# A change to a kernel

A Trainium2 kernel in raw Bass for eight cores. Each change is traced through the code before it is run; then its result is given, and at the end why.

## The inputs

From the reference program:

~~~python
kernel_name = 'mk_dlrm_tower_d1_rec_r8_a5f686'
~~~

The reference program's inputs, by name, type and shape, before any split over the cores:

~~~text
dense_ctx: float32 [512, 16]
ids: int32 [512, 64]
tbl_0: float32 [125000, 16]
tbl_1: float32 [1250, 16]
tbl_2: float32 [12500, 16]
tbl_3: float32 [1000, 16]
tbl_4: float32 [125000, 16]
tbl_5: float32 [1250, 16]
tbl_6: float32 [1000, 16]
tbl_7: float32 [125000, 16]
tbl_8: float32 [12500, 16]
tbl_9: float32 [125000, 16]
tbl_10: float32 [1000, 16]
tbl_11: float32 [12500, 16]
tbl_12: float32 [125000, 16]
tbl_13: float32 [1000, 16]
tbl_14: float32 [1000, 16]
tbl_15: float32 [12500, 16]
tbl_16: float32 [1000, 16]
tbl_17: float32 [125000, 16]
tbl_18: float32 [1250, 16]
tbl_19: float32 [1000, 16]
tbl_20: float32 [125000, 16]
tbl_21: float32 [125000, 16]
tbl_22: float32 [1000, 16]
tbl_23: float32 [1250, 16]
tbl_24: float32 [12500, 16]
tbl_25: float32 [125000, 16]
tbl_26: float32 [1000, 16]
tbl_27: float32 [125000, 16]
tbl_28: float32 [1000, 16]
tbl_29: float32 [125000, 16]
tbl_30: float32 [1250, 16]
tbl_31: float32 [1250, 16]
tbl_32: float32 [1250, 16]
tbl_33: float32 [125000, 16]
tbl_34: float32 [125000, 16]
tbl_35: float32 [125000, 16]
tbl_36: float32 [1000, 16]
tbl_37: float32 [12500, 16]
tbl_38: float32 [12500, 16]
tbl_39: float32 [12500, 16]
tbl_40: float32 [12500, 16]
tbl_41: float32 [1250, 16]
tbl_42: float32 [1250, 16]
tbl_43: float32 [1250, 16]
tbl_44: float32 [1000, 16]
tbl_45: float32 [1250, 16]
tbl_46: float32 [1000, 16]
tbl_47: float32 [1000, 16]
tbl_48: float32 [12500, 16]
tbl_49: float32 [1000, 16]
tbl_50: float32 [1250, 16]
tbl_51: float32 [1000, 16]
tbl_52: float32 [1000, 16]
tbl_53: float32 [1000, 16]
tbl_54: float32 [1250, 16]
tbl_55: float32 [1000, 16]
tbl_56: float32 [12500, 16]
tbl_57: float32 [1250, 16]
tbl_58: float32 [1000, 16]
tbl_59: float32 [12500, 16]
tbl_60: float32 [1250, 16]
tbl_61: float32 [1250, 16]
tbl_62: float32 [12500, 16]
tbl_63: float32 [12500, 16]
W_top1: float32 [400, 512]
b_top1: float32 [512]
W_top2: float32 [512, 256]
b_top2: float32 [256]
W_top3: float32 [256, 1]
L0_rec_W0: float32 [128, 4096]
L0_rec_b0: float32 [128]
L0_rec_W1: float32 [128, 8192]
L0_rec_b1: float32 [128]
L0_rec_W2: float32 [128, 8192]
L0_rec_b2: float32 [128]
~~~

## The kernel

This version passes the check below. Parts that the changes do not touch are left out, as marked.

~~~python
from contextlib import ExitStack
import concourse.bass as bass
from concourse import mybir
ALU = mybir.AluOpType
ACT = mybir.ActivationFunctionType
AX = mybir.AxisListType
F32 = mybir.dt.float32
I32 = mybir.dt.int32
U32 = mybir.dt.uint32
FR = mybir.dt.float32r
P = 128
CORES = 8
BATCH, FIELDS, EMBED, MAPS = 512 // CORES, 64, 16, 128
HID1, HID2 = 512, 256
KH1, KH2 = HID1 // P, HID2 // P
SAMPLES = 16
NBLOCKS = BATCH // SAMPLES
COLS = SAMPLES * EMBED
LOOKUPS = SAMPLES // 2
CHUNKS = 2
NCHUNKS = NBLOCKS * CHUNKS
CHUNK_SAMPLES = P // EMBED
BANK = 512
HT, FT = 16, 8
NI0, NJ = FIELDS // HT, FIELDS // FT
HALF = P // 2
PAIR = "pair"
# ... lines 28 to 32 left out
N_SECOND = sum(i != PAIR for i, _ in L1_TILES)
NGROUPS = len(L1_GROUPS)
RING = 3
GROUP_COLS = 4 * COLS
QUAD = BANK // MAPS
QUADS = FIELDS // QUAD
NQUADS = NCHUNKS * QUADS
BLOCK_QUADS = CHUNKS * QUADS
Z_BANKS = 5
WHOLE_QUADS = QUADS
POOL_QUADS = [1, 3, 6, 8, 11, 13]
POOL_QUADS_AT = {0: [], 1: [7, 10, 13], NCHUNKS - 1: [1, 3, 5, 7, 9]}
SCALED = 3
L1_AT = [[16, 18, 20, 22, 24], [13, 16, 19, 22, 25], [8, 12, 16, 20, 24]]
PRODUCT_AHEAD = 4
X1_AFTER, X0T_AFTER = 2, 4
FINISH_AT, GRAM_AT = 3, (6, 9)
RAW_PIECES, SPLIT_SLICES = 4, 8
SLICE = FIELDS * MAPS // SPLIT_SLICES
class Group:
    def __init__(self, c, x):
        self.c, self.x, self.tiles, self.n = c, x, L1_GROUPS[x], c * NGROUPS + x
        self.buf = self.n % RING
        self.first, self.last = x == 0, x == NGROUPS - 1
GROUPS = [Group(c, x) for c in range(NBLOCKS) for x in range(NGROUPS)]
GROUP_AT = {(g.c - 1) * BLOCK_QUADS + L1_AT[g.c - 1][g.x]: g for g in GROUPS if g.c}
PRODUCT_AT = {at - PRODUCT_AHEAD: g for at, g in GROUP_AT.items()}
X1_AT = {(c - 1) * BLOCK_QUADS + L1_AT[c - 1][-1] + X1_AFTER: c for c in range(1, NBLOCKS)}
X0T_AT = {(c - 1) * BLOCK_QUADS + L1_AT[c - 1][-1] + X0T_AFTER: c for c in range(1, NBLOCKS)}
def chunk_of(n):
    return n // QUADS
def first_field(n):
    return n % QUADS * QUAD
def by_pool(n):
    return n % QUADS in POOL_QUADS_AT.get(chunk_of(n), POOL_QUADS)
def pool_quads(end):
    return sum(by_pool(n) for n in range(end))
def dve_terms(end):
    return QUAD * (end - pool_quads(end))
# ... lines 72 to 78 left out
def taken_at(n):
    return pool_steps(n) + 1
def pool_quad(at):
    return next(n for n in range(NQUADS) if by_pool(n) and pool_quads(n) == at)
SET = 32
SIDE = P // SET
NSETS = BATCH // SET
L3_STEPS = FIELDS // SIDE
PIECES = 4
X0_BANKS = [("h", 0), ("f", 0), ("f", 2), ("f", 4), ("f", 6), ("h", 2)]
X0_ASKED = [3, 4, 5, 6, 6]
WARM_UP = 42
def dlrm_tower(nc, ins, out):
    with ExitStack() as ctx:
        def sb(name, shape, dt=F32):
            return ctx.enter_context(nc.sbuf_tensor(name, shape, dt))
        def ps(name, shape):
            return ctx.enter_context(nc.psum_tensor(name, shape, F32))
        def sem(name):
            return ctx.enter_context(nc.semaphore(name))
        w0 = sb("w0", [P, len(L1_TILES), P])
        w1_high = sb("w1_high", [P, FIELDS * MAPS], FR)
        w1_low = sb("w1_low", [P, FIELDS * MAPS], FR)
        w2 = sb("w2", [P, FIELDS, MAPS])
        w1_raw = w2[:, :, :].rearrange("p f o -> p (f o)")
        consts = sb("consts", [P, P + SET + 2 + 2 + KH2 + CHUNK_SAMPLES])
        ident, fold = consts[:, 0:P], consts[:, P:P + SET]
        pair_mask, bias02 = consts[:, P + SET:P + SET + 2], consts[:, P + SET + 2:P + SET + 4]
        wt3 = consts[:, P + SET + 4:P + SET + 4 + KH2]
        sample_mask = consts[:, P + SET + 4 + KH2:]
        bias1 = sb("bias1", [P, 2, MAPS])
        bias3_sum = sb("bias3_sum", [P, 1])
        ids = sb("ids", [P, NBLOCKS * LOOKUPS + 1], I32)
        table_rows = sb("table_rows", [P, NBLOCKS * LOOKUPS], I32)
        emb = sb("emb", [P, NBLOCKS * LOOKUPS, EMBED])
        x0f = sb("x0f", [P, NJ * COLS])
        x0h = sb("x0h", [P, NI0 * COLS])
        x0t = sb("x0t", [P, 2, CHUNKS, FIELDS])
        x0d = sb("x0d", [P, 2, CHUNKS, 2, FIELDS])
        prod = sb("prod", [P, RING, GROUP_COLS])
        w0_second = prod[:, :, :].rearrange("p r n -> p (r n)")[:, 0:N_SECOND * P].rearrange("p (n o) -> p n o", o=P)
        x1 = sb("x1", [P, COLS])
        x1_high = sb("x1_high", [P, 2, COLS], FR)
        x1_low = sb("x1_low", [P, 2, COLS], FR)
        scaled = sb("scaled", [P, SCALED, BANK])
        sums_dve = sb("sums_dve", [P, 2, 2, MAPS])
        sums_pool = sb("sums_pool", [P, 2, BANK])
        x2t = sb("x2t", [P, NCHUNKS, MAPS])
        gram = sb("gram", [P, FIELDS, BATCH])
        early = gram[:, :, :].rearrange("p f b -> p (f b)")
        sel_h = early[:, 0:2 * NI0 * P]
        sel_f = early[:, 2 * NI0 * P:2 * (NI0 + NJ) * P]
        part3 = sb("part3", [P, NSETS, MAPS])
        sums = sb("sums", [P, 3, BATCH])
        hid1 = sb("hid1", [P, KH1 * BATCH])
        hid2 = sb("hid2", [P, KH2 * BATCH])
        y = sb("y", [1, BATCH])
        dense = sb("dense", [EMBED + 1, BATCH])
# ... lines 137 to 139 left out
        x0h_dram = [nc.dram_tensor(f"x0h_dram{c}", (HT, NI0, COLS), F32, kind="Internal").ap() for c in range(NBLOCKS)]
        x0f_dram = [nc.dram_tensor(f"x0f_dram{c}", (FT, NJ, COLS), F32, kind="Internal").ap() for c in range(NBLOCKS)]
        l1_ps = ps("l1_ps", [P, BANK])
        z_ps = ps("z_ps", [P, Z_BANKS, BANK])
        g_ps = ps("g_ps", [P, 2, BANK])
        x0_ps = [z_ps[:, n, :] for n in range(Z_BANKS)] + [g_ps[:, 0, :]]
        t_ps = g_ps[:, 1, :]
        sum2_ps, hid1_ps = z_ps[:, 3, 0:BATCH], z_ps[:, 4, 0:KH1 * BATCH]
        l3_ps = [l1_ps[:, 0:MAPS], z_ps[:, 0, 0:MAPS]]
        sum3_ps, hid2_ps, y_ps = z_ps[:, 1, 0:BATCH], z_ps[:, 2, 0:KH2 * BATCH], z_ps[0:1, 3, 0:BATCH]
        last_gram_ps = [g_ps[:, 0, 0:P], g_ps[:, 1, 0:P], z_ps[:, 1, 0:P], z_ps[:, 2, 0:P]]
        ids_in, consts_in, bias1_in, rows_ready = sem("ids_in"), sem("consts_in"), sem("bias1_in"), sem("rows_ready")
        w0_in, mlp_in = sem("w0_in"), sem("mlp_in")
        raw_in = [sem(f"raw_in{n}") for n in range(RAW_PIECES)]
        w2_in = [sem(f"w2_in{n}") for n in range(PIECES)]
        w0_folded, w_high_ready, w_low_ready = sem("w0_folded"), sem("w_high_ready"), sem("w_low_ready")
        gathered = [sem(f"gathered{c}") for c in range(NBLOCKS)]
        x0_stored = [sem(f"x0_stored{c}") for c in range(NBLOCKS)]
        x0h_in = [sem(f"x0h_in{half}") for half in range(2)]
        x0f_in = [sem(f"x0f_in{half}") for half in range(2)]
        sel_h_ready, sel_f_ready, x0_spread, x0_copied = sem("sel_h_ready"), sem("sel_f_ready"), sem("x0_spread"), sem("x0_copied")
        x0t_filled, x0t_ready, x0d_ready = sem("x0t_filled"), sem("x0t_ready"), sem("x0d_ready")
        prod_ready, prod_used = sem("prod_ready"), sem("prod_used")
        x1_ready, x1_high_ready, x1_low_ready, sum1_done = sem("x1_ready"), sem("x1_high_ready"), sem("x1_low_ready"), sem("sum1_done")
        quad_done, dve_summed = sem("quad_done"), sem("dve_summed")
        scaled_ready, pool_summed = sem("scaled_ready"), sem("pool_summed")
        chunk_summed, x2_ready = sem("chunk_summed"), sem("x2_ready")
        gram_ps_done, gram_copied, gram_by_dve = sem("gram_ps_done"), sem("gram_copied"), sem("gram_by_dve")
        l3_filled, part3_ready, sum3_filled, sum3_done = sem("l3_filled"), sem("part3_ready"), sem("sum3_filled"), sem("sum3_done")
        sum2_filled, sum2_done = sem("sum2_filled"), sem("sum2_done")
        mlp_filled, mlp_ready, bias_ready, out_written = sem("mlp_filled"), sem("mlp_ready"), sem("bias_ready"), sem("out_written")
        block = ctx.enter_context(nc.Block())
        def lookups(c):
            return slice(c * LOOKUPS, (c + 1) * LOOKUPS)
        def samples(c):
            return slice(c * SAMPLES, (c + 1) * SAMPLES)
        def x0_tiles(n):
            kind, first = X0_BANKS[n]
            return (x0h if kind == "h" else x0f)[:, first * COLS:(first + 2) * COLS]
        def weight_slice(w, n):
            return w[:, n * SLICE:(n + 1) * SLICE]
        def quad_weights(w, n):
            return w[:, first_field(n) * MAPS:(first_field(n) + QUAD) * MAPS]
        def quad_bank(n):
            return z_ps[:, n % Z_BANKS, :]
# ... lines 185 to 187 left out
        def gram_of(k):
            return gram[:, :, k * CHUNK_SAMPLES:(k + 1) * CHUNK_SAMPLES].rearrange("h f (u v a) -> h v u a f", u=2, a=2)
# ... lines 190 to 194 left out
        def _(pool):
            def gather(c, q):
                nc.gpsimd.indirect_dma_start(
                    out=emb[:, q, :], out_offset=None, in_=ins["table"],
                    in_offset=bass.IndirectOffsetOnAxis(ap=table_rows[:, q:q + 1].bitcast(U32), axis=0)
                ).then_inc(gathered[c], 16)
            def weights_low(n):
                pool.wait_ge(w_high_ready, n + 1)
                nc.gpsimd.tensor_tensor(weight_slice(w1_low, n), weight_slice(w1_raw, n), weight_slice(w1_high, n).bitcast(F32),
                                        ALU.subtract).then_inc(w_low_ready, 1)
            pool.wait_ge(rows_ready, 1)
            for q in range(LOOKUPS):
                gather(0, q)
            pool.wait_ge(prod_ready, 1)
            for q in range(LOOKUPS, 2 * LOOKUPS):
                gather(1, q)
            for n in range(SPLIT_SLICES):
                weights_low(n)
            ahead = {QUADS + 2 * q: (2, 2 * LOOKUPS + q) for q in range(LOOKUPS)}
            ahead |= {BLOCK_QUADS + 2 * q: (3, 3 * LOOKUPS + q) for q in range(LOOKUPS)}
            steps = 0
            for n in range(NQUADS):
                if n in ahead:
                    pool.wait_ge(dve_summed, dve_terms(n))
                    gather(*ahead[n])
                k, at = chunk_of(n), pool_quads(n)
                place, last = at - pool_quads(k * QUADS), pool_quads((k + 1) * QUADS) - 1
                if not by_pool(n) or place == 0:
                    continue
                total = sums_pool[:, k % 2, :]
                if place > 1:
                    pool.wait_ge(pool_summed, steps)
                elif k >= 2:
                    pool.wait_ge(x2_ready, k - 1)
                pool.wait_ge(scaled_ready, at + 1)
                nc.gpsimd.tensor_tensor(total, total if place > 1 else scaled[:, (at - 1) % SCALED, :], scaled[:, at % SCALED, :],
                                        ALU.add).then_inc(pool_summed, 1)
                steps += 1
                if at == last:
                    for half in (2 * MAPS, MAPS):
                        pool.wait_ge(pool_summed, steps)
                        nc.gpsimd.tensor_tensor(total[:, 0:half], total[:, 0:half], total[:, half:2 * half], ALU.add).then_inc(pool_summed, 1)
                        steps += 1
        @block.sync
        def _(sp):
            sp.dma_start(ids[:, :], ins["ids"]).then_inc(ids_in, 16)
            sp.dma_start(consts[:, :], ins["consts"]).then_inc(consts_in, 16)
            sp.dma_start(w0[:, :, :], ins["w0_first"]).then_inc(w0_in, 16)
            sp.dma_start(w0_second, ins["w0_second"]).then_inc(w0_in, 16)
            def load_raw(n):
                fields = slice(n * FIELDS // RAW_PIECES, (n + 1) * FIELDS // RAW_PIECES)
                sp.dma_start(w2[:, fields, :], ins["w1"][:, fields, :]).then_inc(raw_in[n], 16)
            def store_x0(c):
                half = COLS // 2
                sp.wait_ge(gathered[c], 16 * LOOKUPS)
                for s in range(2):
                    rows = emb[s * FIELDS:(s + 1) * FIELDS, lookups(c), :].rearrange("f q d -> f (q d)")
                    for to in (x0h_dram[c], x0f_dram[c]):
                        sp.dma_start(to[:, :, s * half:(s + 1) * half].rearrange("r n k -> n r k"), rows).then_inc(x0_stored[c], 16)
            def spread_x0h(c, half):
                tiles, rows = NI0 // 2, x0h_dram[c]
                sp.dma_start(x0h[:, half * tiles * COLS:(half + 1) * tiles * COLS],
                             bass.AP(rows.tensor, rows.offset + half * tiles * COLS, [[NI0 * COLS, HT], [0, FT], [1, tiles * COLS]])
                             ).then_inc(x0h_in[half], 16)
            def spread_x0f(c, half):
                tiles, rows = NJ // 2, x0f_dram[c]
                sp.dma_start(x0f[:, half * tiles * COLS:(half + 1) * tiles * COLS],
                             bass.AP(rows.tensor, rows.offset + half * tiles * COLS, [[0, HT], [NJ * COLS, FT], [1, tiles * COLS]])
                             ).then_inc(x0f_in[half], 16)
            def spread_x0(c):
                sp.wait_ge(prod_ready, c * NGROUPS)
                sp.wait_ge(x0_stored[c], 16 * 4)
                spread_x0h(c, 0)
                spread_x0f(c, 0)
                spread_x0f(c, 1)
                spread_x0h(c, 1)
            load_raw(0)
            sp.dma_start(bias1[:, :, :], ins["bias1"]).then_inc(bias1_in, 16)
            sp.wait_ge(gathered[0], 16 * LOOKUPS)
            for n in range(1, RAW_PIECES):
                load_raw(n)
            store_x0(1)
            spread_x0(1)
            sp.wait_ge(w_low_ready, SPLIT_SLICES)
            sp.wait_ge(quad_done, WHOLE_QUADS)
            for n in range(PIECES):
                fields = slice(n * FIELDS // PIECES, (n + 1) * FIELDS // PIECES)
                sp.dma_start(w2[:, fields, :], ins["w2"][:, fields, :]).then_inc(w2_in[n], 16)
            store_x0(2)
            spread_x0(2)
            store_x0(3)
            spread_x0(3)
            sp.dma_start(dense[:, :], ins["dense"]).then_inc(mlp_in, 16)
            sp.dma_start(bias2[:, :], ins["bias2"]).then_inc(mlp_in, 16)
            sp.wait_ge(prod_ready, NBLOCKS * NGROUPS)
            sp.dma_start(wt1[:, 0:3, :], ins["wt1"].rearrange("(k p) n -> p k n", p=P)).then_inc(mlp_in, 16)
            sp.dma_start(wt1[0:EMBED + 1, 3, :], ins["wt1_dense"]).then_inc(mlp_in, 16)
            sp.dma_start(wt2, ins["wt2"].rearrange("(k p) n -> p k n", p=P)).then_inc(mlp_in, 16)
            sp.wait_ge(mlp_ready, 3)
            sp.dma_start(out.rearrange("b a -> a b"), y[0:1, :]).then_inc(out_written, 16)
            sp.wait_ge(out_written, 16)
        @block.vector
        def _(dve):
            dve.wait_ge(ids_in, 16)
            nc.vector.tensor_tensor(table_rows[:, :], ids[:, 0:NBLOCKS * LOOKUPS],
                                    ids[:, NBLOCKS * LOOKUPS:].to_broadcast([P, NBLOCKS * LOOKUPS]), ALU.add).then_inc(rows_ready, 1)
            dve.wait_ge(consts_in, 16)
            nc.vector.tensor_copy(sel_h.rearrange("p (n r) -> p n r", r=FT), ident.unsqueeze(2).to_broadcast([P, P, FT])).then_inc(sel_h_ready, 1)
            dve.wait_ge(w0_in, 16 * 2)
            n = 0
            for at, (i, j) in enumerate(L1_TILES):
                if i != PAIR:
                    rows = slice(HALF if j == 2 * i else 0, P)
                    nc.vector.tensor_tensor(w0[rows, at, :], w0[rows, at, :], w0_second[rows, n, :], ALU.add).then_inc(w0_folded, 1)
                    n += 1
            x0h_tiles = x0h[:, :].rearrange("p (n k) -> p n k", k=COLS)
            x0f_tiles = x0f[:, :].rearrange("p (n k) -> p n k", k=COLS)
            def to(g, rows, first, count):
                return prod[rows, g.buf, first * COLS:(first + count) * COLS].rearrange("p (n k) -> p n k", k=COLS)
            def product(g):
# ... lines 315 to 332 left out
                for s, (kind, i) in enumerate(g.tiles):
                    if kind == PAIR:
                        for rows, e in ((slice(HALF, P), i), (slice(0, HALF), i + 1)):
                            made = nc.vector.tensor_tensor(prod[rows, g.buf, s * COLS:(s + 1) * COLS], x0h_tiles[HALF:P, e, :],
                                                           x0f_tiles[HALF:P, 2 * e + 1, :], ALU.mult)
                made.then_inc(prod_ready, 1)
            def low_x1(c):
                dve.wait_ge(x1_high_ready, c + 1)
                if c >= 2:
                    dve.wait_ge(quad_done, (c - 1) * BLOCK_QUADS)
                nc.vector.tensor_tensor(x1_low[:, c % 2, :], x1[:, :], x1_high[:, c % 2, :].bitcast(F32), ALU.subtract).then_inc(x1_low_ready, 1)
                nc.vector.tensor_reduce(sums[:, 0, samples(c)], x1[:, :].rearrange("p (b d) -> p b d", d=EMBED), AX.X, ALU.add).then_inc(sum1_done, 1)
            def sum_quad(n):
                k = chunk_of(n)
                first = dve_terms(k * QUADS)
                if n % BLOCK_QUADS == 0:
                    dve.wait_ge(x0t_ready, n // BLOCK_QUADS + 1)
                if n % QUADS == 0 and k >= 2:
                    dve.wait_ge(x2_ready, k - 1)
                dve.wait_ge(quad_done, n + 1)
                for f in range(QUAD):
                    term = dve_terms(n) + f
                    total = sums_dve[:, k % 2, f % 2, :]
                    if term >= first + 2:
                        dve.wait_ge(dve_summed, term - 1)
                    nc.vector.scalar_tensor_tensor(total, quad_bank(n)[:, f * MAPS:(f + 1) * MAPS], scale_of(n, f),
                                                   total if term >= first + 2 else bias1[:, f, :], ALU.mult, ALU.add).then_inc(dve_summed, 1)
            def finish_x2(k):
                dve.wait_ge(dve_summed, all_terms(k))
                both = sums_dve[:, k % 2, 0, :], sums_dve[:, k % 2, 1, :]
                if all_steps(k) == all_steps(k - 1):
                    nc.vector.tensor_tensor(x2t[:, k, :], *both, ALU.add).then_inc(x2_ready, 1)
                    return
                nc.vector.tensor_tensor(both[0], *both, ALU.add).then_inc(chunk_summed, 1)
                dve.wait_ge(pool_summed, all_steps(k))
                dve.wait_ge(chunk_summed, sum(all_steps(e) > all_steps(e - 1) for e in range(k + 1)))
                nc.vector.tensor_tensor(x2t[:, k, :], both[0], sums_pool[:, k % 2, 0:MAPS], ALU.add).then_inc(x2_ready, 1)
            for g in GROUPS[:NGROUPS]:
                product(g)
            low_x1(0)
            dve.wait_ge(bias1_in, 16)
            for n in range(NQUADS):
                if not by_pool(n):
# ... lines 376 to 383 left out
            finish_x2(k)
            dve.wait_ge(gram_ps_done, 2 * k + 1)
            for r in (2, 3):
                nc.vector.tensor_copy(gram_of(k)[:, r % 2, r // 2], last_gram_ps[r].rearrange("h (a f) -> h a f", f=FIELDS)).then_inc(gram_by_dve, 1)
        @block.scalar
        def _(act):
            act.wait_ge(consts_in, 16)
            nc.scalar.activation(sel_f.rearrange("p (n h f) -> p n h f", h=HT, f=FT),
                                 ident.rearrange("p (n f) -> p n f", f=FT).unsqueeze(2).to_broadcast([P, 2 * NJ, HT, FT]),
                                 ACT.Copy).then_inc(sel_f_ready, 1)
            def weights_high(n):
                if n % (SPLIT_SLICES // RAW_PIECES) == 0:
                    act.wait_ge(raw_in[n * RAW_PIECES // SPLIT_SLICES], 16)
                nc.scalar.activation(weight_slice(w1_high, n), weight_slice(w1_raw, n), ACT.Copy).then_inc(w_high_ready, 1)
            def turned_x0(c):
                act.wait_ge(x0t_filled, c + 1)
                if c >= 2:
                    act.wait_ge(dve_summed, dve_terms((c - 1) * BLOCK_QUADS))
                    act.wait_ge(gram_ps_done, 2 * CHUNKS * (c - 1))
                turned = t_ps[:, 0:P].rearrange("p (s f) -> p s f", f=FIELDS)
                nc.scalar.activation(x0t[:, c % 2, :, :], turned, ACT.Copy).then_inc(x0t_ready, 1)
                for a in range(2):
                    made = nc.scalar.mul(x0d[:, c % 2, :, a, :], turned, pair_mask[:, a:a + 1])
                made.then_inc(x0d_ready, 1)
            def store_x1(c):
                act.wait_ge(prod_used, (c + 1) * NGROUPS)
                if c == 1:
                    act.wait_ge(quad_done, WHOLE_QUADS)
                if c:
                    act.wait_ge(x1_low_ready, c)
                    act.wait_ge(sum1_done, c)
                nc.scalar.activation(x1[:, :], l1_ps[:, 0:COLS], ACT.Identity, bias=bias02[:, 0:1]).then_inc(x1_ready, 1)
                act.wait_ge(x1_ready, c + 1)
                if c >= 2:
                    act.wait_ge(quad_done, (c - 1) * BLOCK_QUADS)
                nc.scalar.activation(x1_high[:, c % 2, :], x1[:, :], ACT.Copy).then_inc(x1_high_ready, 1)
            def scale_quad(n):
                at = pool_quads(n)
                if at >= SCALED:
                    old = pool_quad(at - SCALED)
                    act.wait_ge(pool_summed, taken_at(old))
                act.wait_ge(x0t_ready, n // BLOCK_QUADS + 1)
                act.wait_ge(quad_done, n + 1)
                for f in range(QUAD):
                    made = nc.scalar.mul(scaled[:, at % SCALED, f * MAPS:(f + 1) * MAPS], quad_bank(n)[:, f * MAPS:(f + 1) * MAPS], scale_of(n, f))
                made.then_inc(scaled_ready, 1)
            def store_gram(k):
                act.wait_ge(gram_ps_done, 2 * k + 2)
                for b in range(2):
                    nc.scalar.activation(gram_of(k)[:, b], g_ps[:, b, 0:2 * P].rearrange("h (u a f) -> h u a f", u=2, f=FIELDS),
                                         ACT.Copy).then_inc(gram_copied, 1)
            def store_part3(t):
                act.wait_ge(l3_filled, t + 1)
                nc.scalar.activation(part3[:, t, :], l3_ps[t], ACT.Copy).then_inc(part3_ready, 1)
            for n in range(len(X0_BANKS)):
                act.wait_ge(x0_spread, n + 1)
                nc.scalar.activation(x0_tiles(n), x0_ps[n], ACT.Copy).then_inc(x0_copied, 1)
            turned_x0(0)
            nc.scalar.mul(bias3_sum[:, :], bias02[:, 1:2], float(EMBED)).then_inc(bias_ready, 1)
            act.wait_ge(bias_ready, 1)
            for n in range(SPLIT_SLICES // 2):
                weights_high(n)
            store_x1(0)
            for n in range(SPLIT_SLICES // 2, SPLIT_SLICES):
                weights_high(n)
            for n in range(NQUADS):
                if by_pool(n):
                    scale_quad(n)
                if n in X1_AT:
                    store_x1(X1_AT[n])
                if n in X0T_AT:
                    turned_x0(X0T_AT[n])
                if n >= QUADS and n % QUADS == GRAM_AT[1] + 1:
                    store_gram(chunk_of(n) - 1)
            k = NCHUNKS - 1
            act.wait_ge(gram_ps_done, 2 * k + 1)
            for r in (0, 1):
                nc.scalar.activation(gram_of(k)[:, r % 2, r // 2], last_gram_ps[r].rearrange("h (a f) -> h a f", f=FIELDS), ACT.Copy).then_inc(gram_copied, 1)
            act.wait_ge(sum2_filled, 1)
            nc.scalar.activation(sums[:, 1, :], sum2_ps, ACT.Copy).then_inc(sum2_done, 1)
            for t in range(NSETS):
                store_part3(t)
            act.wait_ge(sum3_filled, NSETS)
            nc.scalar.activation(sums[:, 2, :], sum3_ps, ACT.Identity, bias=bias3_sum[:, 0:1]).then_inc(sum3_done, 1)
            act.wait_ge(mlp_filled, 1)
            nc.scalar.activation(hid1[:, :], hid1_ps, ACT.Relu).then_inc(mlp_ready, 1)
            act.wait_ge(mlp_filled, 2)
            nc.scalar.activation(hid2[:, :], hid2_ps, ACT.Relu).then_inc(mlp_ready, 1)
            act.wait_ge(mlp_filled, 3)
            nc.scalar.activation(y[:, :], y_ps, ACT.Copy).then_inc(mlp_ready, 1)
        @block.tensor
        def _(pe):
            def contract(g):
                if g.first and g.c:
                    pe.wait_ge(x1_ready, g.c)
                pe.wait_ge(prod_ready, g.n + 1)
                for s, t in enumerate(g.tiles):
                    mm = nc.tensor.matmul(l1_ps[:, 0:COLS], w0[:, L1_TILES.index(t), :], prod[:, g.buf, s * COLS:(s + 1) * COLS],
                                          start=g.first and s == 0, stop=g.last and s == len(g.tiles) - 1)
                mm.then_inc(prod_used, 1)
            def quad(n):
                c, s = n // BLOCK_QUADS, chunk_of(n) % CHUNKS
                chunk = slice(s * P, (s + 1) * P)
                if n >= Z_BANKS:
                    if by_pool(n - Z_BANKS):
                        pe.wait_ge(scaled_ready, pool_quads(n - Z_BANKS + 1))
                    else:
                        pe.wait_ge(dve_summed, dve_terms(n - Z_BANKS + 1))
                if n < WHOLE_QUADS:
                    pe.wait_ge(x1_ready, 1)
                    pe.wait_ge(raw_in[first_field(n) * RAW_PIECES // FIELDS], 16)
                    nc.tensor.matmul(quad_bank(n), x1[:, chunk], quad_weights(w1_raw, n), start=True, stop=True).then_inc(quad_done, 1)
                    return
                if n < 2 * QUADS:
                    pe.wait_ge(w_low_ready, first_field(n) * SPLIT_SLICES // FIELDS + 1)
                if n % BLOCK_QUADS == 0 or n == WHOLE_QUADS:
                    pe.wait_ge(x1_high_ready, c + 1)
                high, low = x1_high[:, c % 2, chunk], x1_low[:, c % 2, chunk]
                nc.tensor.matmul(quad_bank(n), high, quad_weights(w1_high, n), start=True, stop=False)
                nc.tensor.matmul(quad_bank(n), high, quad_weights(w1_low, n), start=False, stop=False)
                if n % BLOCK_QUADS == 0 or n == WHOLE_QUADS:
                    pe.wait_ge(x1_low_ready, c + 1)
                nc.tensor.matmul(quad_bank(n), low, quad_weights(w1_high, n), start=False, stop=True).then_inc(quad_done, 1)
            def turn_x0(c):
                pe.wait_ge(gathered[c], 16 * LOOKUPS)
                if c:
                    pe.wait_ge(gram_copied, 2 * (CHUNKS * c - 1))
                rows = emb[:, lookups(c), :].rearrange("p q d -> p (q d)")
                nc.tensor.transpose(t_ps[:, 0:P], rows, ident).then_inc(x0t_filled, 1)
            def make_gram(k, rs):
                c, s = k // CHUNKS, k % CHUNKS
                if 0 in rs:
                    pe.wait_ge(x2_ready, k + 1)
                    pe.wait_ge(gram_copied, 2 * k)
                    pe.wait_ge(x0d_ready, min(c + 1 + s, NBLOCKS))
                else:
                    pe.wait_ge(gram_ps_done, 2 * k + 1)
                for r in rs:
                    rows = slice(32 * r, 32 * r + 32)
                    to = g_ps[:, r % 2, r // 2 * P:(r // 2 + 1) * P] if k < NCHUNKS - 1 else last_gram_ps[r]
                    mm = nc.tensor.matmul(to, x2t[rows, k, :], x0d[rows, c % 2, s, :, :].rearrange("p a f -> p (a f)"), start=True, stop=True)
                mm.then_inc(gram_ps_done, 1)
            def sum_x2(k):
                return nc.tensor.matmul(sum2_ps[:, k * CHUNK_SAMPLES:(k + 1) * CHUNK_SAMPLES], x2t[:, k, :], sample_mask, start=True, stop=True,
                                        skip_group_check=True)
            def layer3(t, first, end):
                for e in range(first, end):
                    if t == 0 and e % (L3_STEPS // PIECES) == 0:
                        pe.wait_ge(w2_in[e * PIECES // L3_STEPS], 16)
                    for j in range(SIDE):
                        f = SIDE * e + j
                        mm = nc.tensor.matmul(l3_ps[t][j * SET:(j + 1) * SET, :], gram[:, f, t * SET:(t + 1) * SET], w2[:, f, :],
                                              start=e == 0, stop=e == L3_STEPS - 1)
                if end == L3_STEPS:
                    mm.then_inc(l3_filled, 1)
            def sum_side(t):
                pe.wait_ge(part3_ready, t + 1)
                nc.tensor.matmul(sum3_ps[:, t * SET:(t + 1) * SET], part3[:, t, :], fold, start=True, stop=True,
                                 skip_group_check=True).then_inc(sum3_filled, 1)
            def hidden1(n, stop=False):
                rows, rhs = (P, sums[:, n, :]) if n < 3 else (EMBED + 1, dense[:, :])
                for m in range(KH1):
                    mm = nc.tensor.matmul(hid1_ps[:, m * BATCH:(m + 1) * BATCH], wt1[0:rows, n, m * P:(m + 1) * P], rhs,
                                          start=n == 0 and m == 0, stop=stop, skip_group_check=True)
                if stop:
                    mm.then_inc(mlp_filled, 1)
            def hidden2(n):
                for m in range(KH2):
                    if n is None:
                        weights, rhs = bias2[:, m * P:(m + 1) * P], bias2[:, HID2:]
                    else:
                        weights, rhs = wt2[:, n, m * P:(m + 1) * P], hid1[:, n * BATCH:(n + 1) * BATCH]
                    mm = nc.tensor.matmul(hid2_ps[:, m * BATCH:(m + 1) * BATCH], weights, rhs, start=n is None and m == 0,
                                          stop=n == KH1 - 1, skip_group_check=True)
                if n == KH1 - 1:
                    mm.then_inc(mlp_filled, 1)
            def select_x0():
                pe.wait_ge(sel_h_ready, 1)
                pe.wait_ge(sel_f_ready, 1)
                pe.wait_ge(gathered[0], 16 * LOOKUPS)
                rows = emb[:, 0:LOOKUPS, :].rearrange("p q d -> p (q d)")
                for n, (kind, first) in enumerate(X0_BANKS):
                    for t in range(2):
                        for s in range(2):
                            tiles, at = (sel_h, s * NI0 + first + t) if kind == "h" else (sel_f, s * NJ + first + t)
                            to = x0_ps[n][:, (2 * t + s) * P:(2 * t + s + 1) * P]
                            mm = nc.tensor.matmul(to, tiles[:, at * P:(at + 1) * P], rows, start=True, stop=True)
                    mm.then_inc(x0_spread, 1)
            pe.wait_ge(consts_in, 16)
            for n in range(WARM_UP):
                nc.tensor.matmul(t_ps[:, 0:P], ident, ident, start=True, stop=True)
            select_x0()
            turn_x0(0)
            pe.wait_ge(w0_folded, N_SECOND)
            for g in GROUPS[:NGROUPS]:
                contract(g)
            for n in range(NQUADS):
# ... lines 581 to 583 left out
                    turn_x0(X0T_AT[n])
                if n >= QUADS and n % QUADS in GRAM_AT:
                    make_gram(chunk_of(n) - 1, [(0, 1), (2, 3)][GRAM_AT.index(n % QUADS)])
                quad(n)
            k = NCHUNKS - 1
            pe.wait_ge(gram_copied, 2 * k)
            pe.wait_ge(x0d_ready, NBLOCKS)
            layer3(0, 0, 6)
            pe.wait_ge(scaled_ready, pool_quads(NQUADS))
            pe.wait_ge(dve_summed, dve_terms(NQUADS - 3))
            for e in range(k):
                sum_x2(e)
            make_gram(k, (0, 1, 2, 3))
            sum_x2(k).then_inc(sum2_filled, 1)
            layer3(0, 6, L3_STEPS)
            pe.wait_ge(mlp_in, 16 * 5)
            pe.wait_ge(sum1_done, NBLOCKS)
            hidden1(0)
            hidden1(3)
            pe.wait_ge(gram_copied, 2 * k + 2)
            pe.wait_ge(gram_by_dve, 2)
            layer3(1, 0, L3_STEPS)
            hidden2(None)
            sum_side(0)
            sum_side(1)
            pe.wait_ge(sum2_done, 1)
            hidden1(1)
            pe.wait_ge(sum3_done, 1)
            hidden1(2, stop=True)
            pe.wait_ge(mlp_ready, 1)
# ... lines 614 to 619 left out
def kernel(**inputs):
# ... lines 621 to 633 left out
    consts = [np.eye(P, dtype=np.float32), (np.arange(P)[:, None] % SET == np.arange(SET)).astype(np.float32),
              (np.arange(P)[:, None] // EMBED % 2 == np.arange(2)).astype(np.float32)]
    arrays = {
# ... lines 637 to 640 left out
        "w2": w2.reshape(MAPS, MAPS, FIELDS).transpose(1, 2, 0),
        "bias1": np.broadcast_to(np.stack([a["L0_rec_b1"], np.zeros(MAPS, np.float32)]), (P, 2, MAPS)),
        "consts": np.concatenate(consts + [np.stack([a["L0_rec_b0"], a["L0_rec_b2"]], axis=1),
                                           a["W_top3"].reshape(KH2, P).T,
                                           (np.arange(P)[:, None] // EMBED == np.arange(CHUNK_SAMPLES)).astype(np.float32)], axis=1),
        "wt1": a["W_top1"][0:3 * MAPS], "wt1_dense": np.concatenate([a["W_top1"][3 * MAPS:], a["b_top1"][None]]),
        "wt2": a["W_top2"], "bias2": np.concatenate([a["b_top2"], np.ones(BATCH, np.float32)])[None],
    }
# ... lines 649 to 654 left out
        dense = np.concatenate([a["dense_ctx"][k * BATCH:(k + 1) * BATCH].T, np.ones((1, BATCH), np.float32)])
# ... lines 656 to 658 left out
    aps = {name: nc.dram_tensor(f"in_{name}", x.shape, mybir.dt.from_np(x.dtype), kind="ExternalInput").ap()
           for name, x in cores[0].items()}
    out = nc.dram_tensor("out", (BATCH, 1), F32, kind="ExternalOutput").ap()
# ... lines 662 to 665 left out
~~~

## The check

Each version is built for the chip and then run in the instruction-level simulator with its race detector on. The run must end, and the outputs must be finite and agree with the reference within bounds. A version can fail by a data race, a semaphore race, a deadlock, NaN or inf, wrong values, a read of memory that it has not written, or a refusal by the build. The simulator fills memory that was never written with NaN and refuses most reads of bytes that still belong to an earlier tile.

## Change 1, to the kernel above

~~~diff
--- before.py
+++ after.py
@@ -20,6 +20,7 @@
 CHUNKS = 2
 NCHUNKS = NBLOCKS * CHUNKS
 CHUNK_SAMPLES = P // EMBED
+PAIR_COLS = 2 * (FIELDS + 1)
 BANK = 512
 HT, FT = 16, 8
 NI0, NJ = FIELDS // HT, FIELDS // FT
@@ -40,14 +41,14 @@
 BLOCK_QUADS = CHUNKS * QUADS
 Z_BANKS = 5
 WHOLE_QUADS = QUADS
-POOL_QUADS = [1, 3, 6, 8, 11, 13]
-POOL_QUADS_AT = {0: [], 1: [7, 10, 13], NCHUNKS - 1: [1, 3, 5, 7, 9]}
+POOL_QUADS = [1, 3, 5, 7, 9, 11, 13]
+POOL_QUADS_AT = {0: [], 1: [6, 9, 11, 13], NCHUNKS - 1: [1, 3, 5, 7, 9, 11]}
 SCALED = 3
-L1_AT = [[16, 18, 20, 22, 24], [13, 16, 19, 22, 25], [8, 12, 16, 20, 24]]
-PRODUCT_AHEAD = 4
-X1_AFTER, X0T_AFTER = 2, 4
-FINISH_AT, GRAM_AT = 3, (6, 9)
-RAW_PIECES, SPLIT_SLICES = 4, 8
+L1_AT = [[17, 19, 21, 23, 25], [8, 12, 16, 20, 24], [8, 12, 16, 20, 24]]
+PRODUCT_AHEAD = 3
+X1_AFTER, X0T_AFTER = 2, 5
+FINISH_AT, GRAM_AT = 4, (6, 9)
+RAW_PIECES, SPLIT_SLICES, DVE_SLICES = 4, 8, 2
 SLICE = FIELDS * MAPS // SPLIT_SLICES
 class Group:
     def __init__(self, c, x):
@@ -85,6 +86,7 @@
 NSETS = BATCH // SET
 L3_STEPS = FIELDS // SIDE
 PIECES = 4
+L3_AMONG, HID1_AMONG = {5: (0, 4), 7: (4, 8), 9: (8, 12), 11: (12, 16)}, 14
 X0_BANKS = [("h", 0), ("f", 0), ("f", 2), ("f", 4), ("f", 6), ("h", 2)]
 X0_ASKED = [3, 4, 5, 6, 6]
 WARM_UP = 42
@@ -101,11 +103,10 @@
         w1_low = sb("w1_low", [P, FIELDS * MAPS], FR)
         w2 = sb("w2", [P, FIELDS, MAPS])
         w1_raw = w2[:, :, :].rearrange("p f o -> p (f o)")
-        consts = sb("consts", [P, P + SET + 2 + 2 + KH2 + CHUNK_SAMPLES])
+        consts = sb("consts", [P, P + SET + 2 + 2 + KH2])
         ident, fold = consts[:, 0:P], consts[:, P:P + SET]
         pair_mask, bias02 = consts[:, P + SET:P + SET + 2], consts[:, P + SET + 2:P + SET + 4]
-        wt3 = consts[:, P + SET + 4:P + SET + 4 + KH2]
-        sample_mask = consts[:, P + SET + 4 + KH2:]
+        wt3 = consts[:, P + SET + 4:]
         bias1 = sb("bias1", [P, 2, MAPS])
         bias3_sum = sb("bias3_sum", [P, 1])
         ids = sb("ids", [P, NBLOCKS * LOOKUPS + 1], I32)
@@ -114,7 +115,7 @@
         x0f = sb("x0f", [P, NJ * COLS])
         x0h = sb("x0h", [P, NI0 * COLS])
         x0t = sb("x0t", [P, 2, CHUNKS, FIELDS])
-        x0d = sb("x0d", [P, 2, CHUNKS, 2, FIELDS])
+        x0d = sb("x0d", [P, 2, CHUNKS, 2, FIELDS + 1])
         prod = sb("prod", [P, RING, GROUP_COLS])
         w0_second = prod[:, :, :].rearrange("p r n -> p (r n)")[:, 0:N_SECOND * P].rearrange("p (n o) -> p n o", o=P)
         x1 = sb("x1", [P, COLS])
@@ -124,12 +125,13 @@
         sums_dve = sb("sums_dve", [P, 2, 2, MAPS])
         sums_pool = sb("sums_pool", [P, 2, BANK])
         x2t = sb("x2t", [P, NCHUNKS, MAPS])
-        gram = sb("gram", [P, FIELDS, BATCH])
+        gram = sb("gram", [P, FIELDS + 1, BATCH])
+        sums2 = gram[:, FIELDS, :]
         early = gram[:, :, :].rearrange("p f b -> p (f b)")
         sel_h = early[:, 0:2 * NI0 * P]
         sel_f = early[:, 2 * NI0 * P:2 * (NI0 + NJ) * P]
         part3 = sb("part3", [P, NSETS, MAPS])
-        sums = sb("sums", [P, 3, BATCH])
+        sums = sb("sums", [P, 2, BATCH])
         hid1 = sb("hid1", [P, KH1 * BATCH])
         hid2 = sb("hid2", [P, KH2 * BATCH])
         y = sb("y", [1, BATCH])
@@ -143,11 +145,11 @@
         z_ps = ps("z_ps", [P, Z_BANKS, BANK])
         g_ps = ps("g_ps", [P, 2, BANK])
         x0_ps = [z_ps[:, n, :] for n in range(Z_BANKS)] + [g_ps[:, 0, :]]
-        t_ps = g_ps[:, 1, :]
-        sum2_ps, hid1_ps = z_ps[:, 3, 0:BATCH], z_ps[:, 4, 0:KH1 * BATCH]
+        t_ps = [g_ps[:, 1, 0:P]] + [l1_ps[:, COLS:COLS + P]] * (NBLOCKS - 1)
+        hid1_ps = l1_ps[:, P:P + KH1 * BATCH]
         l3_ps = [l1_ps[:, 0:MAPS], z_ps[:, 0, 0:MAPS]]
         sum3_ps, hid2_ps, y_ps = z_ps[:, 1, 0:BATCH], z_ps[:, 2, 0:KH2 * BATCH], z_ps[0:1, 3, 0:BATCH]
-        last_gram_ps = [g_ps[:, 0, 0:P], g_ps[:, 1, 0:P], z_ps[:, 1, 0:P], z_ps[:, 2, 0:P]]
+        last_gram_ps = [bank[:, 0:PAIR_COLS] for bank in (g_ps[:, 0, :], g_ps[:, 1, :], z_ps[:, 1, :], z_ps[:, 2, :])]
         ids_in, consts_in, bias1_in, rows_ready = sem("ids_in"), sem("consts_in"), sem("bias1_in"), sem("rows_ready")
         w0_in, mlp_in = sem("w0_in"), sem("mlp_in")
         raw_in = [sem(f"raw_in{n}") for n in range(RAW_PIECES)]
@@ -158,6 +160,7 @@
         x0h_in = [sem(f"x0h_in{half}") for half in range(2)]
         x0f_in = [sem(f"x0f_in{half}") for half in range(2)]
         sel_h_ready, sel_f_ready, x0_spread, x0_copied = sem("sel_h_ready"), sem("sel_f_ready"), sem("x0_spread"), sem("x0_copied")
+        ones_ready, w_low_by_dve = sem("ones_ready"), sem("w_low_by_dve")
         x0t_filled, x0t_ready, x0d_ready = sem("x0t_filled"), sem("x0t_ready"), sem("x0d_ready")
         prod_ready, prod_used = sem("prod_ready"), sem("prod_used")
         x1_ready, x1_high_ready, x1_low_ready, sum1_done = sem("x1_ready"), sem("x1_high_ready"), sem("x1_low_ready"), sem("sum1_done")
@@ -166,7 +169,6 @@
         chunk_summed, x2_ready = sem("chunk_summed"), sem("x2_ready")
         gram_ps_done, gram_copied, gram_by_dve = sem("gram_ps_done"), sem("gram_copied"), sem("gram_by_dve")
         l3_filled, part3_ready, sum3_filled, sum3_done = sem("l3_filled"), sem("part3_ready"), sem("sum3_filled"), sem("sum3_done")
-        sum2_filled, sum2_done = sem("sum2_filled"), sem("sum2_done")
         mlp_filled, mlp_ready, bias_ready, out_written = sem("mlp_filled"), sem("mlp_ready"), sem("bias_ready"), sem("out_written")
         block = ctx.enter_context(nc.Block())
         def lookups(c):
@@ -208,9 +210,9 @@
             pool.wait_ge(prod_ready, 1)
             for q in range(LOOKUPS, 2 * LOOKUPS):
                 gather(1, q)
-            for n in range(SPLIT_SLICES):
+            for n in range(DVE_SLICES, SPLIT_SLICES):
                 weights_low(n)
-            ahead = {QUADS + 2 * q: (2, 2 * LOOKUPS + q) for q in range(LOOKUPS)}
+            ahead = {QUADS - 1 + q: (2, 2 * LOOKUPS + q) for q in range(LOOKUPS)}
             ahead |= {BLOCK_QUADS + 2 * q: (3, 3 * LOOKUPS + q) for q in range(LOOKUPS)}
             steps = 0
             for n in range(NQUADS):
@@ -275,13 +277,14 @@
                 load_raw(n)
             store_x0(1)
             spread_x0(1)
-            sp.wait_ge(w_low_ready, SPLIT_SLICES)
+            store_x0(2)
+            spread_x0(2)
+            sp.wait_ge(w_low_by_dve, DVE_SLICES)
+            sp.wait_ge(w_low_ready, SPLIT_SLICES - DVE_SLICES)
             sp.wait_ge(quad_done, WHOLE_QUADS)
             for n in range(PIECES):
                 fields = slice(n * FIELDS // PIECES, (n + 1) * FIELDS // PIECES)
                 sp.dma_start(w2[:, fields, :], ins["w2"][:, fields, :]).then_inc(w2_in[n], 16)
-            store_x0(2)
-            spread_x0(2)
             store_x0(3)
             spread_x0(3)
             sp.dma_start(dense[:, :], ins["dense"]).then_inc(mlp_in, 16)
@@ -300,6 +303,8 @@
                                     ids[:, NBLOCKS * LOOKUPS:].to_broadcast([P, NBLOCKS * LOOKUPS]), ALU.add).then_inc(rows_ready, 1)
             dve.wait_ge(consts_in, 16)
             nc.vector.tensor_copy(sel_h.rearrange("p (n r) -> p n r", r=FT), ident.unsqueeze(2).to_broadcast([P, P, FT])).then_inc(sel_h_ready, 1)
+            nc.vector.tensor_copy(x0d[:, :, :, :, FIELDS].rearrange("p b s a -> p (b s) a"),
+                                  pair_mask.unsqueeze(1).to_broadcast([P, 2 * CHUNKS, 2])).then_inc(ones_ready, 1)
             dve.wait_ge(w0_in, 16 * 2)
             n = 0
             for at, (i, j) in enumerate(L1_TILES):
@@ -340,7 +345,8 @@
                 dve.wait_ge(x1_high_ready, c + 1)
                 if c >= 2:
                     dve.wait_ge(quad_done, (c - 1) * BLOCK_QUADS)
-                nc.vector.tensor_tensor(x1_low[:, c % 2, :], x1[:, :], x1_high[:, c % 2, :].bitcast(F32), ALU.subtract).then_inc(x1_low_ready, 1)
+                nc.vector.scalar_tensor_tensor(x1_low[:, c % 2, :], l1_ps[:, 0:COLS], bias02[:, 0:1], x1_high[:, c % 2, :].bitcast(F32),
+                                               ALU.add, ALU.subtract).then_inc(x1_low_ready, 1)
                 nc.vector.tensor_reduce(sums[:, 0, samples(c)], x1[:, :].rearrange("p (b d) -> p b d", d=EMBED), AX.X, ALU.add).then_inc(sum1_done, 1)
             def sum_quad(n):
                 k = chunk_of(n)
@@ -369,6 +375,10 @@
                 nc.vector.tensor_tensor(x2t[:, k, :], both[0], sums_pool[:, k % 2, 0:MAPS], ALU.add).then_inc(x2_ready, 1)
             for g in GROUPS[:NGROUPS]:
                 product(g)
+            for n in range(DVE_SLICES):
+                dve.wait_ge(w_high_ready, n + 1)
+                nc.vector.tensor_tensor(weight_slice(w1_low, n), weight_slice(w1_raw, n), weight_slice(w1_high, n).bitcast(F32),
+                                        ALU.subtract).then_inc(w_low_by_dve, 1)
             low_x1(0)
             dve.wait_ge(bias1_in, 16)
             for n in range(NQUADS):
@@ -384,7 +394,7 @@
             finish_x2(k)
             dve.wait_ge(gram_ps_done, 2 * k + 1)
             for r in (2, 3):
-                nc.vector.tensor_copy(gram_of(k)[:, r % 2, r // 2], last_gram_ps[r].rearrange("h (a f) -> h a f", f=FIELDS)).then_inc(gram_by_dve, 1)
+                nc.vector.tensor_copy(gram_of(k)[:, r % 2, r // 2], last_gram_ps[r].rearrange("h (a f) -> h a f", a=2)).then_inc(gram_by_dve, 1)
         @block.scalar
         def _(act):
             act.wait_ge(consts_in, 16)
@@ -400,10 +410,10 @@
                 if c >= 2:
                     act.wait_ge(dve_summed, dve_terms((c - 1) * BLOCK_QUADS))
                     act.wait_ge(gram_ps_done, 2 * CHUNKS * (c - 1))
-                turned = t_ps[:, 0:P].rearrange("p (s f) -> p s f", f=FIELDS)
+                turned = t_ps[c].rearrange("p (s f) -> p s f", f=FIELDS)
                 nc.scalar.activation(x0t[:, c % 2, :, :], turned, ACT.Copy).then_inc(x0t_ready, 1)
                 for a in range(2):
-                    made = nc.scalar.mul(x0d[:, c % 2, :, a, :], turned, pair_mask[:, a:a + 1])
+                    made = nc.scalar.mul(x0d[:, c % 2, :, a, 0:FIELDS], turned, pair_mask[:, a:a + 1])
                 made.then_inc(x0d_ready, 1)
             def store_x1(c):
                 act.wait_ge(prod_used, (c + 1) * NGROUPS)
@@ -430,7 +440,7 @@
             def store_gram(k):
                 act.wait_ge(gram_ps_done, 2 * k + 2)
                 for b in range(2):
-                    nc.scalar.activation(gram_of(k)[:, b], g_ps[:, b, 0:2 * P].rearrange("h (u a f) -> h u a f", u=2, f=FIELDS),
+                    nc.scalar.activation(gram_of(k)[:, b], g_ps[:, b, 0:2 * PAIR_COLS].rearrange("h (u a f) -> h u a f", u=2, a=2),
                                          ACT.Copy).then_inc(gram_copied, 1)
             def store_part3(t):
                 act.wait_ge(l3_filled, t + 1)
@@ -447,24 +457,23 @@
             for n in range(SPLIT_SLICES // 2, SPLIT_SLICES):
                 weights_high(n)
             for n in range(NQUADS):
-                if by_pool(n):
-                    scale_quad(n)
+                if n >= QUADS and n % QUADS == GRAM_AT[1] + 1:
+                    store_gram(chunk_of(n) - 1)
                 if n in X1_AT:
                     store_x1(X1_AT[n])
                 if n in X0T_AT:
                     turned_x0(X0T_AT[n])
-                if n >= QUADS and n % QUADS == GRAM_AT[1] + 1:
-                    store_gram(chunk_of(n) - 1)
+                if by_pool(n):
+                    scale_quad(n)
+                if n == NQUADS - QUADS + HID1_AMONG - 1:
+                    store_part3(0)
             k = NCHUNKS - 1
             act.wait_ge(gram_ps_done, 2 * k + 1)
             for r in (0, 1):
-                nc.scalar.activation(gram_of(k)[:, r % 2, r // 2], last_gram_ps[r].rearrange("h (a f) -> h a f", f=FIELDS), ACT.Copy).then_inc(gram_copied, 1)
-            act.wait_ge(sum2_filled, 1)
-            nc.scalar.activation(sums[:, 1, :], sum2_ps, ACT.Copy).then_inc(sum2_done, 1)
-            for t in range(NSETS):
-                store_part3(t)
+                nc.scalar.activation(gram_of(k)[:, r % 2, r // 2], last_gram_ps[r].rearrange("h (a f) -> h a f", a=2), ACT.Copy).then_inc(gram_copied, 1)
+            store_part3(1)
             act.wait_ge(sum3_filled, NSETS)
-            nc.scalar.activation(sums[:, 2, :], sum3_ps, ACT.Identity, bias=bias3_sum[:, 0:1]).then_inc(sum3_done, 1)
+            nc.scalar.activation(sums[:, 1, :], sum3_ps, ACT.Identity, bias=bias3_sum[:, 0:1]).then_inc(sum3_done, 1)
             act.wait_ge(mlp_filled, 1)
             nc.scalar.activation(hid1[:, :], hid1_ps, ACT.Relu).then_inc(mlp_ready, 1)
             act.wait_ge(mlp_filled, 2)
@@ -475,7 +484,8 @@
         def _(pe):
             def contract(g):
                 if g.first and g.c:
-                    pe.wait_ge(x1_ready, g.c)
+                    pe.wait_ge(x0d_ready, g.c)
+                    pe.wait_ge(x1_low_ready, g.c)
                 pe.wait_ge(prod_ready, g.n + 1)
                 for s, t in enumerate(g.tiles):
                     mm = nc.tensor.matmul(l1_ps[:, 0:COLS], w0[:, L1_TILES.index(t), :], prod[:, g.buf, s * COLS:(s + 1) * COLS],
@@ -507,25 +517,23 @@
             def turn_x0(c):
                 pe.wait_ge(gathered[c], 16 * LOOKUPS)
                 if c:
-                    pe.wait_ge(gram_copied, 2 * (CHUNKS * c - 1))
+                    pe.wait_ge(x1_low_ready, c + 1)
                 rows = emb[:, lookups(c), :].rearrange("p q d -> p (q d)")
-                nc.tensor.transpose(t_ps[:, 0:P], rows, ident).then_inc(x0t_filled, 1)
+                nc.tensor.transpose(t_ps[c], rows, ident).then_inc(x0t_filled, 1)
             def make_gram(k, rs):
                 c, s = k // CHUNKS, k % CHUNKS
                 if 0 in rs:
                     pe.wait_ge(x2_ready, k + 1)
                     pe.wait_ge(gram_copied, 2 * k)
-                    pe.wait_ge(x0d_ready, min(c + 1 + s, NBLOCKS))
+                    pe.wait_ge(x0d_ready, c + 1)
+                    pe.wait_ge(ones_ready, 1)
                 else:
                     pe.wait_ge(gram_ps_done, 2 * k + 1)
                 for r in rs:
                     rows = slice(32 * r, 32 * r + 32)
-                    to = g_ps[:, r % 2, r // 2 * P:(r // 2 + 1) * P] if k < NCHUNKS - 1 else last_gram_ps[r]
+                    to = g_ps[:, r % 2, r // 2 * PAIR_COLS:(r // 2 + 1) * PAIR_COLS] if k < NCHUNKS - 1 else last_gram_ps[r]
                     mm = nc.tensor.matmul(to, x2t[rows, k, :], x0d[rows, c % 2, s, :, :].rearrange("p a f -> p (a f)"), start=True, stop=True)
                 mm.then_inc(gram_ps_done, 1)
-            def sum_x2(k):
-                return nc.tensor.matmul(sum2_ps[:, k * CHUNK_SAMPLES:(k + 1) * CHUNK_SAMPLES], x2t[:, k, :], sample_mask, start=True, stop=True,
-                                        skip_group_check=True)
             def layer3(t, first, end):
                 for e in range(first, end):
                     if t == 0 and e % (L3_STEPS // PIECES) == 0:
@@ -541,7 +549,7 @@
                 nc.tensor.matmul(sum3_ps[:, t * SET:(t + 1) * SET], part3[:, t, :], fold, start=True, stop=True,
                                  skip_group_check=True).then_inc(sum3_filled, 1)
             def hidden1(n, stop=False):
-                rows, rhs = (P, sums[:, n, :]) if n < 3 else (EMBED + 1, dense[:, :])
+                rows, rhs = [(P, sums[:, 0, :]), (P, sums2), (P, sums[:, 1, :]), (EMBED + 1, dense[:, :])][n]
                 for m in range(KH1):
                     mm = nc.tensor.matmul(hid1_ps[:, m * BATCH:(m + 1) * BATCH], wt1[0:rows, n, m * P:(m + 1) * P], rhs,
                                           start=n == 0 and m == 0, stop=stop, skip_group_check=True)
@@ -571,7 +579,7 @@
                     mm.then_inc(x0_spread, 1)
             pe.wait_ge(consts_in, 16)
             for n in range(WARM_UP):
-                nc.tensor.matmul(t_ps[:, 0:P], ident, ident, start=True, stop=True)
+                nc.tensor.matmul(g_ps[:, 1, 0:P], ident, ident, start=True, stop=True)
             select_x0()
             turn_x0(0)
             pe.wait_ge(w0_folded, N_SECOND)
@@ -584,29 +592,26 @@
                     turn_x0(X0T_AT[n])
                 if n >= QUADS and n % QUADS in GRAM_AT:
                     make_gram(chunk_of(n) - 1, [(0, 1), (2, 3)][GRAM_AT.index(n % QUADS)])
+                if n >= NQUADS - QUADS and n % QUADS in L3_AMONG:
+                    pe.wait_ge(gram_copied, 2 * CHUNKS * (NBLOCKS // 2))
+                    pe.wait_ge(x0d_ready, NBLOCKS)
+                    layer3(0, *L3_AMONG[n % QUADS])
+                if n == NQUADS - QUADS + HID1_AMONG:
+                    pe.wait_ge(part3_ready, 1)
+                    pe.wait_ge(mlp_in, 16 * 5)
+                    pe.wait_ge(sum1_done, NBLOCKS)
+                    hidden1(0)
+                    hidden1(3)
                 quad(n)
             k = NCHUNKS - 1
-            pe.wait_ge(gram_copied, 2 * k)
-            pe.wait_ge(x0d_ready, NBLOCKS)
-            layer3(0, 0, 6)
             pe.wait_ge(scaled_ready, pool_quads(NQUADS))
-            pe.wait_ge(dve_summed, dve_terms(NQUADS - 3))
-            for e in range(k):
-                sum_x2(e)
             make_gram(k, (0, 1, 2, 3))
-            sum_x2(k).then_inc(sum2_filled, 1)
-            layer3(0, 6, L3_STEPS)
-            pe.wait_ge(mlp_in, 16 * 5)
-            pe.wait_ge(sum1_done, NBLOCKS)
-            hidden1(0)
-            hidden1(3)
             pe.wait_ge(gram_copied, 2 * k + 2)
             pe.wait_ge(gram_by_dve, 2)
             layer3(1, 0, L3_STEPS)
             hidden2(None)
             sum_side(0)
             sum_side(1)
-            pe.wait_ge(sum2_done, 1)
             hidden1(1)
             pe.wait_ge(sum3_done, 1)
             hidden1(2, stop=True)
@@ -641,8 +646,7 @@
         "w2": w2.reshape(MAPS, MAPS, FIELDS).transpose(1, 2, 0),
         "bias1": np.broadcast_to(np.stack([a["L0_rec_b1"], np.zeros(MAPS, np.float32)]), (P, 2, MAPS)),
         "consts": np.concatenate(consts + [np.stack([a["L0_rec_b0"], a["L0_rec_b2"]], axis=1),
-                                           a["W_top3"].reshape(KH2, P).T,
-                                           (np.arange(P)[:, None] // EMBED == np.arange(CHUNK_SAMPLES)).astype(np.float32)], axis=1),
+                                           a["W_top3"].reshape(KH2, P).T], axis=1),
         "wt1": a["W_top1"][0:3 * MAPS], "wt1_dense": np.concatenate([a["W_top1"][3 * MAPS:], a["b_top1"][None]]),
         "wt2": a["W_top2"], "bias2": np.concatenate([a["b_top2"], np.ones(BATCH, np.float32)])[None],
     }
~~~

### Trace

1. The diff, in order.
- Constants: `PAIR_COLS` = 130. The Pool quads move (chunk 1: 6, 9, 11, 13; chunk 7: six quads; the middle chunks: seven). `L1_AT`, `PRODUCT_AHEAD` 3, `X0T_AFTER` 5 and `FINISH_AT` 4 move. `DVE_SLICES` = 2 and `L3_AMONG`/`HID1_AMONG` are new.
- SBUF: `consts` loses 8 columns, `x0d` gains a column per (buffer, chunk, a), `gram` gains row 64 (`sums2`), and `sums` goes from 3 rows to 2.
- PSUM: `t_ps` becomes a list (g bank 1, then `l1_ps[:, 256:384]`). `hid1_ps` moves to `l1_ps[:, 128:384]`, `sum2_ps` goes, and `last_gram_ps` is 130 wide.
- Semaphores: `ones_ready` and `w_low_by_dve` are added; `sum2_filled` and `sum2_done` go.
- Pool: `weights_low` runs over slices 2..7, and the block 2 gathers sit at n = 15..22.
- SP: block 2 store/spread moves before the w2 load; the wait on the low weights is split.
- DVE: ones column, slices 0 and 1 of `w1_low`, `low_x1` from `l1_ps`, last gram copies of 130 columns.
- ACT: `turned_x0` source and width, `store_gram` width and place, `scale_quad` last, `store_part3(0)` inside the loop, no sum2 copy.
- PE: `contract` waits, `turn_x0` wait, `make_gram` waits and widths, no `sum_x2`, `layer3(0)` and `hidden1` among the last quads.
- Host: the sample mask leaves `consts`.

2. Space. `gram` grows by 64·4 = 256 B, `x0d` by 8·4 = 32 B, `consts` shrinks by 32 B, `sums` by 256 B. The net is 0 B. PSUM still holds 1 + 5 + 2 = 8 banks.

3. Gram with the extra column. `x0d[:, :, :, :, FIELDS]` receives `pair_mask`, so column 64 of pair member a sums `x2t` over that sample's 16 partitions, which replaces `sum_x2`. Two 130-column outputs end at 260, inside 512. `gram_of(k)` yields (v, u, a, 65), and `r = 2u + v` puts sample 2r + a at 4u + 2v + a. PE takes `ones_ready` ≥ 1 before the first gram, and ACT writes only `0:FIELDS`, so the two writers are disjoint. The selection tiles alias `gram` up to column 2·12·128 = 3072 of 4160. The first `store_gram` follows `gram_ps_done` from PE, which comes after `select_x0`. Consistent.

4. Is the l1 bank shared safely, now that DVE reads it too? `store_x1(c)` reads it on ACT, then waits `x1_ready` and writes `x1_high`. `low_x1(c)` waits `x1_high_ready, c + 1`, so the DVE read follows the ACT read. `turn_x0(c)`, c ≥ 1, waits `x1_low_ready, c + 1` and writes after DVE. `contract` for c + 1 waits `x0d_ready, c + 1` and `x1_low_ready, c + 1`, past the ACT reads of the transpose. For c = 0 the transpose sits in g bank 1, and the first `make_gram` (n = 22) waits `x0d_ready, 1`. The new `scalar_tensor_tensor` has one PSUM tensor input and an SBUF pointer scalar, within the single-PSUM-tensor rule of the Trainium skill's PSUM page. No collision.

5. The split of `w1_low`. Writers now:
- DVE: `for n in range(DVE_SLICES)`, slices 0 and 1, each `.then_inc(w_low_by_dve, 1)`.
- Pool: `for n in range(DVE_SLICES, SPLIT_SLICES): weights_low(n)`, slices 2..7, each `.then_inc(w_low_ready, 1)`.

`w_low_ready` therefore ends at 6 and `w_low_by_dve` at 2. SP matches: `w_low_by_dve, DVE_SLICES` (2) and `w_low_ready, SPLIT_SLICES - DVE_SLICES` (6). The DVE slices wait `w_high_ready` 1 and 2, given by ACT before `store_x1(0)`, so they cannot block there.

6. Does the PE reader follow the split? `quad(n)` is in no hunk: the diff goes from `contract` to `turn_x0`. It keeps
`if n < 2 * QUADS: pe.wait_ge(w_low_ready, first_field(n) * SPLIT_SLICES // FIELDS + 1)`.
QUADS = 16, and `first_field(n) = n % 16 * 4`.
- n = 16, 17: fields 0, 4 give 1.
- n = 18, 19: 2.
- n = 20, 21: 3. n = 22, 23: 4. n = 24, 25: 5. n = 26, 27: 6.
- n = 28, 29: fields 48, 52, 48·8//64 + 1 = 7.
- n = 30, 31: 8.

The count never passes 6. The printed code has no other `w_low_ready` increment; lines 376 to 383, 315 to 332 and 581 to 583 are left out, but no hunk alters anything there, and the passing code reached exactly 8 by Pool alone. `quad(28)` waits for ever.

7. Could a race on slices 0 and 1 appear first, since PE never waits `w_low_by_dve`? At n = 16 PE needs slice 0 and waits `w_low_ready` 1, which is Pool's slice 2. But that same `quad(16)` waits `dve_summed, dve_terms(12)` = 48 for its bank. Those increments come from DVE instructions queued after both slices, and the Trainium skill's PSUM page calls the VectorE queue strict FIFO. `quad(18)` for slice 1 waits still later terms. For slices 2..5 the Pool count is two further on than needed: at n = 20 the value 3 means slices 2, 3, 4. These reads are ordered.

8. Does anything else stop the run before quad 28? Products for block 1 come at DVE n = 14, 16, 18, 20, 22, contracts at PE n = 17, 19, 21, 23, 25. With RING = 3, product 8 at DVE 20 needs group 5, contracted at PE 17, and product 9 at 22 needs group 6 from PE 19. The waits inside `product` are left out. `make_gram(0)` at PE 22 needs `x2_ready` 1 from `finish_x2(0)`, placed by `FINISH_AT` at 20; its call is in left-out lines. Block 2 gathers wait `dve_terms(15)` up to `dve_terms(22)`, met without quad 28. `spread_x0(2)` asks for `prod_ready` 10, reached at DVE 22. Nothing printed blocks earlier.

9. What the stuck PE blocks. DVE waits `quad_done, 29` at n = 28. ACT has passed `store_x1(1)` at 27 and then waits on `scale_quad(29)` or, at n = 30, on `turned_x0(1)`. Pool waits on `scaled_ready` or `dve_summed`. None of them raises `w_low_ready`, so the stop is permanent.

10. Later places, briefly. `layer3(0)` at n = 117, 119, 121, 123 uses `l1_ps[:, 0:128]`; its wait `gram_copied` 8 covers chunks 0..3, and t = 0 reads samples 0..31, exactly those. `hidden1(0)` with `start` at n = 126 comes after `part3_ready` 1, so clearing the bank's bits costs nothing. `store_part3(0)` on ACT at n = 125 waits `l3_filled`, raised after PE n = 123. These hold but are never reached.

11. Weighing. The unmet count is certain on every schedule: 7 asked of a semaphore whose last value is 6. The printed orders before it close without a race. The expected first failure is a hang, with PE in front of quad 28.

Verdict before the run: it deadlocks (chance of passing: 2 in 100).

### Result

The version deadlocked.

~~~text
DeadlockException: Deadlock detected!
simulate(): machine quiescent with 21 timeline(s) still parked — deadlock:
  core 0 I-1366: parked on SemWait { wait: SyncWait { sync_type: semaphore, id: 144, ant_name: Some("quad_done"), wait_mode: sem_ge_imm, wait_value: Some(30), wait_reg: None }, receive_overhead_ns: 8 }
  core 0 I-153: parked on SemWait { wait: SyncWait { sync_type: semaphore, id: 146, ant_name: Some("scaled_ready"), wait_mode: sem_ge_imm, wait_value: Some(4), wait_reg: None }, receive_overhead_ns: 35 }
[cut]
~~~

## Trying a fix

Step 6 found this: `quad(28)` asks `w_low_ready` for 7 of 6. Behind it, `scale_quad(29)` on ACT is parked on `quad_done` 30, and Pool on the `scaled_ready` 4 that it would give. The PE wait must follow the split, naming each slice's own writer.

~~~diff
--- before.py
+++ after.py
@@ -506,5 +506,9 @@
                     return
                 if n < 2 * QUADS:
-                    pe.wait_ge(w_low_ready, first_field(n) * SPLIT_SLICES // FIELDS + 1)
+                    part = first_field(n) * SPLIT_SLICES // FIELDS
+                    if part < DVE_SLICES:
+                        pe.wait_ge(w_low_by_dve, part + 1)
+                    else:
+                        pe.wait_ge(w_low_ready, part - DVE_SLICES + 1)
                 if n % BLOCK_QUADS == 0 or n == WHOLE_QUADS:
                     pe.wait_ge(x1_high_ready, c + 1)
~~~

Quads 16 to 19 now ask `w_low_by_dve` for 1 and 2, and quads 20 to 31 ask `w_low_ready` for 1 to 6, so every count is given and every slice has its writer ordered before the read. No space changes. The remaining risk is the part never reached: the moved `low_x1` and product calls in left-out lines, and the shared l1 bank among the last quads. The printed orders there hold, which favours a pass. Chance of passing: 88 in 100.

The patched version passed the check.

The run confirms that the new waits close the hang and that the later part, reached for the first time, passes; the patched version was not run on a chip. The patch cures the fault and gives up nothing of the change; SP's waits were already split. The forecast's "the part never reached" is too wide for "product calls": block 1's came before the stop, since the contracts before quad 28 need `prod_ready` 10.

## Why change 1 failed

The deciding rule is arithmetic in the code: a wait above the highest count that a semaphore reaches is never met. Before the change Pool made all the slices of `w1_low` in order, so slice number plus one was both the count to ask for and a count that Pool reached. A chip would be harmed too, since an unsatisfiable semaphore wait is a cause of kernel hangs on the Trainium skill's page on debugging hangs (not run).

The trace in hindsight. The trace's forecast was right, and step 6 decided it. Step 9 is loose in two places. "or, at n = 30, on `turned_x0(1)`" does not happen: ACT meets `scale_quad(29)` first and parks there. "`scaled_ready` or `dve_summed`" is `scaled_ready` alone: Pool parks at n = 29, before its next gather at n = 32. Step 8 is borne out, since the left-out calls of `product` and `finish_x2` stopped no run; its place for `finish_x2(0)` was inferred from `FINISH_AT`. Step 7's indirect ordering of slices 0 and 1 raised no report before the stop, and the patched version waits for those slices directly. The pass also agrees with step 10.

To carry over. When part of a producer loop moves to another engine with its own semaphore, recompute every wait on the old semaphore against its new final count, including waits in functions the diff leaves untouched.
